# A change to a kernel

A Trainium2 kernel in Tile for eight cores. Each change is traced through the code before it is run; then its result is given, and at the end why.

## The inputs

From the reference program:

~~~python
kernel_name = 'mk_seq_preln_d1_jaxref_r4_b929b8'
~~~

The reference program's inputs, by name, type and shape, before any split over the cores:

~~~text
L0_attn_x: bfloat16 [4, 2048, 256]
L0_attn_W_in: bfloat16 [1024, 256]
L0_attn_conv_w: bfloat16 [512, 1, 4]
L0_attn_conv_b: bfloat16 [512]
L0_attn_W_x: bfloat16 [33, 512]
L0_attn_W_dt: bfloat16 [512, 1]
L0_attn_b_dt: bfloat16 [512]
L0_attn_A_log: bfloat16 [16]
L0_attn_D: bfloat16 [512]
L0_attn_W_out: bfloat16 [256, 512]
L0_ffn_w1_w: bfloat16 [1024, 256]
L0_ffn_w1_s: bfloat16 [1024]
L0_ffn_w2_w: bfloat16 [1024, 256]
L0_ffn_w2_s: bfloat16 [1024]
L0_ffn_h1_w: bfloat16 [1024, 1024]
L0_ffn_h1_s: bfloat16 [1024]
L0_ffn_h2_w: bfloat16 [1024, 1024]
L0_ffn_h2_s: bfloat16 [1024]
L0_ffn_w3_w: bfloat16 [256, 1024]
L0_ffn_w3_s: bfloat16 [256]
~~~

## The kernel

This version passes the check below.

~~~python
import concourse.bass as bass
import concourse.tile as tile
from concourse import mybir
from concourse.masks import make_identity
BF = mybir.dt.bfloat16
F32 = mybir.dt.float32
ALU = mybir.AluOpType
ACTF = mybir.ActivationFunctionType
ENG = mybir.EngineType
CORES = [list(range(8))]
CHUNKS = (256, 512, 512, 512, 256)
TM = max(CHUNKS)
STARTS = tuple(sum(CHUNKS[:i]) for i in range(len(CHUNKS)))
def input_shard_spec():
    eight = ("core_a", "core_b", "hbm")
    return {
        "L0_ffn_w1_w": (eight, None),
        "L0_ffn_w1_s": (eight,),
        "L0_ffn_w2_w": (eight, None),
        "L0_ffn_w2_s": (eight,),
        "L0_ffn_h1_w": (eight, None),
        "L0_ffn_h1_s": (eight,),
        "L0_ffn_h2_w": (eight, None),
        "L0_ffn_h2_s": (eight,),
        "L0_ffn_w3_w": (eight, None),
        "L0_ffn_w3_s": (eight,),
        "L0_attn_W_out": (eight, None),
        "L0_attn_W_dt": ("hbm", None),
        "L0_attn_b_dt": ("hbm",),
        "L0_attn_D": ("hbm",),
    }
def kernel(tc, ins, outs):
    nc = tc.nc
    out = outs[0]
    x = ins["L0_attn_x"]
    pid = nc.partition_id()
    half = pid % 2
    batch = pid // 2
    with (
        tc.sbuf_pool(name="const", bufs=1) as cp,
        tc.sbuf_pool(name="work", bufs=2) as wp,
        tc.sbuf_pool(name="scan", bufs=2) as sp,
        tc.psum_pool(name="pmisc", bufs=5) as pm,
        tc.psum_pool(name="py", bufs=1) as py,
        tc.tile_pool(name="dram", bufs=2, space=bass.MemoryType.DRAM) as dp,
    ):
        ident = cp.tile([128, 128], BF, name="ident")
        mhalf = cp.tile([128, 4], F32, name="mhalf")
        wn = cp.tile([128, 6, 256], BF, name="wn")
        wx = cp.tile([33, 4, 128], BF, name="wx")
        cw = cp.tile([128, 4, 4], BF, name="cw")
        cb = cp.tile([128, 4], BF, name="cb")
        wdt = cp.tile([33, 256], BF, name="wdt")
        bdt = cp.tile([128, 2], BF, name="bdt")
        alog = cp.tile([128, 16], BF, name="alog")
        dsk = cp.tile([128, 2], BF, name="dsk")
        aneg = cp.tile([128, 16], F32, name="aneg")
        winT = cp.tile([128, 2, 6, 128], BF, name="winT")
        wxT = cp.tile([128, 4, 33], BF, name="wxT")
        cwf = cp.tile([128, 4, 4], F32, name="cwf")
        cbf = cp.tile([128, 4], F32, name="cbf")
        bdtf = cp.tile([128, 2], F32, name="bdtf")
        dskf = cp.tile([128, 2], F32, name="dskf")
        cdiag = cp.tile([128, 4, 4, 128], BF, name="cdiag")
        ddiag = cp.tile([128, 2, 128], BF, name="ddiag")
        state = cp.tile([128, 32, 2], F32, name="state")
        warm = cp.tile([128, 1], F32, name="warm")
        halo = cp.tile([128, 4, 4], BF, name="halo")
        xts = {}
        own = half * 256
        oth = 256 - half * 256
        def load_x(c):
            T, t0 = CHUNKS[c], STARTS[c]
            xt = wp.tile([128, TM // 128, 256], BF, name="xt", tag="xt")
            nc.sync.dma_start(
                out=xt[:, : T // 128, :],
                in_=x[bass.ds(batch, 1), t0 : t0 + T, :].rearrange("o (j p) d -> p (o j) d", p=128),
            )
            xts[c] = xt
        WSPEC = (
            ("w1", 128, 256, "yall"),
            ("w2", 128, 256, "yc"),
            ("W_out", 32, 512, "yy"),
            ("h1", 128, 1024, "hh0"),
            ("h2", 128, 1024, "g1"),
            ("w3", 32, 1024, "wnat"),
        )
        wnat = {}
        sc5 = cp.tile([128, 5], BF, name="sc5")
        scf = cp.tile([128, 5], F32, name="scf")
        def setup_loads():
            nc.vector.memset(sc5[:], 0.0)
            nc.vector.memset(wdt[:], 0.0)
            nc.vector.memset(mhalf[:], -0.5)
            nc.vector.memset(state[:], 0.0)
            nc.vector.memset(warm[:], 0.0)
            make_identity(nc, ident[:])
            load_x(0)
            w_in = ins["L0_attn_W_in"]
            for i, off in enumerate((own, oth, 512 + half * 256)):
                nc.sync.dma_start(
                    out=wn[:, 2 * i : 2 * i + 2, :],
                    in_=w_in[bass.ds(off, 256), :].rearrange("(k p) c -> p k c", p=128),
                )
            for nm, rows, cols, tag in WSPEC:
                t = wp.tile([128, 1024], BF, name="wnat", tag=tag, bufs=1)
                src = ins["L0_attn_W_out" if nm == "W_out" else f"L0_ffn_{nm}_w"]
                nc.sync.dma_start(out=t[:rows, :cols], in_=src[:, :])
                wnat[nm] = t
            nc.sync.dma_start(out=bdt[:], in_=ins["L0_attn_b_dt"][:].rearrange("(k p) -> p k", p=128))
            load_x(1)
            for i, off in enumerate((own, oth)):
                nc.gpsimd.dma_start(
                    out=cw[:, 2 * i : 2 * i + 2, :],
                    in_=ins["L0_attn_conv_w"][bass.ds(off, 256), :, :].rearrange("(k p) o t -> p k (o t)", p=128),
                )
                nc.scalar.dma_start(
                    out=wx[:, 2 * i : 2 * i + 2, :],
                    in_=ins["L0_attn_W_x"][:, bass.ds(off, 256)].rearrange("r (k p) -> r k p", p=128),
                )
            nc.scalar.activation(warm[:], warm[:], ACTF.Silu)
        def late_loads():
            for i, off in enumerate((own, oth)):
                nc.gpsimd.dma_start(
                    out=cb[:, 2 * i : 2 * i + 2],
                    in_=ins["L0_attn_conv_b"][bass.ds(off, 256)].rearrange("(k p) -> p k", p=128),
                )
            for j, (nm, rows) in enumerate((("w1", 128), ("w2", 128), ("h1", 128), ("h2", 128), ("w3", 32))):
                nc.gpsimd.dma_start(out=sc5[:rows, j : j + 1], in_=ins[f"L0_ffn_{nm}_s"][:].unsqueeze(1))
            nc.gpsimd.dma_start(out=wdt[32:33, :], in_=ins["L0_attn_W_dt"][:, :].rearrange("e o -> o e"))
            nc.gpsimd.dma_start(out=dsk[:], in_=ins["L0_attn_D"][:].rearrange("(k p) -> p k", p=128))
            nc.gpsimd.dma_start(out=alog[:], in_=ins["L0_attn_A_log"][:].unsqueeze(0).to_broadcast([128, 16]))
        def setup_weights():
            for g in range(2):
                for k in range(2):
                    pt = pm.tile([128, 3, 128], BF, name="pt", tag="m")
                    for j in range(3):
                        nc.tensor.transpose(pt[:, j, :], wn[:, 3 * g + j, 128 * k : 128 * k + 128], ident[:])
                    nc.scalar.copy(winT[:, k, 3 * g : 3 * g + 3, :], pt[:])
        def setup_wx():
            pt = pm.tile([128, 4, 64], BF, name="pt", tag="m")
            for j in range(4):
                nc.tensor.transpose(pt[:, j, :33], wx[:, j, :], ident[:33, :33])
            nc.scalar.copy(wxT[:], pt[:, :, :33])
        def setup_conv():
            nc.vector.tensor_copy(cwf[:], cw[:])
            for e in range(4):
                for k in range(4):
                    nc.vector.tensor_scalar_mul(cdiag[:, e, k, :], ident[:], cwf[:, e, k : k + 1])
            nc.vector.tensor_copy(cbf[:], cb[:])
            nc.vector.tensor_copy(bdtf[:], bdt[:])
        def setup_d():
            nc.vector.tensor_copy(dskf[:], dsk[:])
            for e in range(2):
                nc.vector.tensor_scalar_mul(ddiag[:, e, :], ident[:], dskf[:, e : e + 1])
        def setup_a():
            nc.scalar.activation(aneg[:], alog[:], ACTF.Exp)
            nc.scalar.mul(aneg[:], aneg[:], -1.0)
        NW1, NH, NW3, NWO = 256, 1024, 256, 128
        o_w1, o_w2, o_wo = 0, NW1, 2 * NW1
        o_h1 = 2 * NW1 + NWO
        o_h2 = o_h1 + NH
        o_w3 = o_h2 + NH
        NTOT = o_w3 + NW3
        wall = cp.tile([128, 8, NTOT], BF, name="wall")
        def weights():
            wmine = wp.tile([128, NTOT], BF, name="wmine", tag="oall", bufs=1)
            nc.vector.tensor_copy(scf[:], sc5[:])
            offs = {"w1": o_w1, "w2": o_w2, "W_out": o_wo, "h1": o_h1, "h2": o_h2, "w3": o_w3}
            scol = {"w1": 0, "w2": 1, "h1": 2, "h2": 3, "w3": 4}
            for nm, rows, cols, _ in WSPEC:
                t = wnat[nm]
                if nm in scol:
                    j = scol[nm]
                    nc.vector.tensor_scalar_mul(t[:rows, :cols], t[:rows, :cols], scf[:rows, j : j + 1])
                else:
                    nc.vector.tensor_scalar_mul(t[:rows, :cols], t[:rows, :cols], 0.5)
                nb = cols // 128
                pt = pm.tile([128, nb, rows], BF, name="pt", tag="m")
                for j in range(nb):
                    nc.tensor.transpose(pt[:, j, :], t[:rows, 128 * j : 128 * j + 128], ident[:rows, :rows])
                off = offs[nm]
                nc.vector.tensor_copy(wmine[:, off : off + nb * rows].rearrange("p (j r) -> p j r", r=rows), pt[:])
                yield
            with tc.collective(replica_groups=CORES, shared_outs=[wall[:]], sems=1) as cc:
                (recv,) = cc.sems
                cc.remote_dma_broadcast_einops(wall[:], wmine[:], remote_sem=recv, repeat="R p f -> S p R f")
                cc.wait_inc(recv, 16, acquire=[wall[:]])
        def ln_stats(src):
            n = len(src)
            st = wp.tile([128, 4, 6], F32, name="lnst", tag="lnst")
            mv = wp.tile([128, 4, 2], F32, name="lnmv", tag="lnmv")
            rs = wp.tile([128, 4, 1], F32, name="lnrs", tag="lnrs")
            p = src[0].shape[0]
            for j in range(n):
                nc.vector.bn_stats(st[:p, j, :], src[j])
            for j in range(n):
                nc.vector.bn_aggr(mv[:p, j, :], st[:p, j, :])
            nc.vector.tensor_scalar_add(rs[:p, :n, :], mv[:p, :n, 1:2], 1e-5)
            return mv, rs
        def ln_pow(st, src):
            rs, p, n = st[1], src[0].shape[0], len(src)
            nc.gpsimd.tensor_tensor(rs[:p, :n, :], rs[:p, :n, :], mhalf[:p, :n].unsqueeze(2), ALU.pow)
        def ln_norm(src, dst, st):
            mv, rs = st
            p = src[0].shape[0]
            for j in range(len(src)):
                nc.vector.tensor_scalar(dst[j], src[j], mv[:p, j, 0:1], rs[:p, j, :], ALU.subtract, ALU.mult)
        class A:
            def __init__(self, c):
                self.c, self.T = c, CHUNKS[c]
            def stats(self):
                n = self.T // 128
                xt = xts.pop(self.c)
                self.src = [xt[:, j, :] for j in range(n)]
                self.st = ln_stats(self.src)
            def pow(self):
                ln_pow(self.st, self.src)
            def norm(self):
                T, n = self.T, self.T // 128
                xn = wp.tile([128, TM // 128, 256], BF, name="xn", tag="xn", bufs=1)
                ln_norm(self.src, [xn[:, j, :] for j in range(n)], self.st)
                self.xnT = wp.tile([128, 2, TM], BF, name="xnT", tag="xnT")
                pt = pm.tile([128, 2, TM], BF, name="pt", tag="m")
                for j in range(n):
                    for k in range(2):
                        nc.tensor.transpose(
                            pt[:, k, 128 * j : 128 * j + 128], xn[:, j, 128 * k : 128 * k + 128], ident[:]
                        )
                nc.scalar.copy(self.xnT[:, :, :T], pt[:, :, :T])
            def inproj(self):
                T = self.T
                self.xpad = xpad = wp.tile([128, 4, TM + 4], BF, name="xpad", tag="xpad", bufs=1)
                if self.c == 0:
                    nc.vector.memset(xpad[:, :, 0:4], 0.0)
                else:
                    nc.scalar.copy(xpad[:, :, 0:4], halo[:])
                for e in range(4):
                    pp = pm.tile([128, TM], F32, name="pp", tag="m")
                    for k in range(2):
                        nc.tensor.matmul(
                            pp[:, :T], lhsT=winT[:, k, e, :], rhs=self.xnT[:, k, :T], start=k == 0, stop=k == 1
                        )
                    nc.scalar.copy(xpad[:, e, 4 : T + 4], pp[:, :T])
                nc.scalar.copy(halo[:], xpad[:, :, T : T + 4])
            def conv(self):
                T = self.T
                self.xc = wp.tile([128, 4, TM], BF, name="xc", tag="xc")
                for e in range(4):
                    pp = pm.tile([128, TM], F32, name="pp", tag="m")
                    for k in range(4):
                        nc.tensor.matmul(
                            pp[:, :T],
                            lhsT=cdiag[:, e, k, :],
                            rhs=self.xpad[:, e, k + 1 : k + 1 + T],
                            start=k == 0,
                            stop=k == 3,
                        )
                    nc.scalar.activation(self.xc[:, e, :T], pp[:, :T], ACTF.Silu, bias=cbf[:, e : e + 1])
            def ssm_(self):
                T = self.T
                ps = pm.tile([33, TM], F32, name="ps", tag="m")
                for e in range(4):
                    nc.tensor.matmul(
                        ps[:, :T], lhsT=wxT[:, e, :], rhs=self.xc[:, e, :T], start=e == 0, stop=e == 3
                    )
                self.ssm = ssm = wp.tile([33, TM], BF, name="ssm", tag="ssm")
                nc.scalar.copy(ssm[:, :T], ps[:, :T])
                self.bcd = dp.tile([32, T], BF, name="bcd", tag="bcd")
                nc.sync.dma_start(out=self.bcd[:, :], in_=ssm[0:32, :T])
                self.bb, self.cc = [], []
                self.bcast(0)
            def dt_(self):
                T, ssm = self.T, self.ssm
                self.dt = wp.tile([128, 2, TM + 2], BF, name="dt", tag="dt")
                nc.vector.memset(self.dt[:, :, 0:2], 1e30)
                for e in range(2):
                    pp = pm.tile([128, TM], F32, name="pp", tag="m")
                    nc.tensor.matmul(
                        pp[:, :T], lhsT=wdt[:, 128 * e : 128 * e + 128], rhs=ssm[:, :T], start=True, stop=True
                    )
                    nc.scalar.activation(self.dt[:, e, 2 : T + 2], pp[:, :T], ACTF.Softplus, bias=bdtf[:, e : e + 1])
            def bcast(self, q):
                T = self.T
                for lst, nm, r in ((self.bb, "bb", 4 * q), (self.cc, "cc_", 16 + 4 * q)):
                    dst = wp.tile([128, 4, TM], BF, name=nm, tag=nm, bufs=6 if nm == "bb" else 5)
                    nc.sync.dma_start(
                        out=dst[:, :, :T],
                        in_=self.bcd[r : r + 4, :].unsqueeze(0).to_broadcast([128, 4, T]),
                    )
                    lst.append(dst)
            def dtx_(self):
                T = self.T
                self.dtx = wp.tile([128, 2, TM], BF, name="dtx", tag="dtx")
                nc.vector.tensor_tensor(
                    self.dtx[:, :, :T], self.dt[:, :, 2 : T + 2], self.xc[:, 0:2, :T], ALU.mult
                )
        class S:
            def __init__(self, a):
                self.a, self.c, self.T = a, a.c, a.T
                self.av, self.hv = {}, {}
            def exps(self, i):
                T = self.T
                t = sp.tile([128, 4 * (TM + 2)], BF, name="a", tag="a", bufs=5)
                for d in range(2):
                    nc.scalar.activation(
                        t[:, 2 * d * (T + 2) : 2 * (d + 1) * (T + 2)].rearrange("p (e t) -> p e t", e=2),
                        self.a.dt[:, :, : T + 2],
                        ACTF.Exp,
                        scale=aneg[:, 2 * i + d : 2 * i + d + 1],
                    )
                self.av[i] = t
            def rows(self, i):
                return self.hv[i][:, : 4 * (self.T + 2)].rearrange("p (d e t) -> p d e t", d=2, e=2)
            def head(self, i):
                self.hv[i] = sp.tile([128, 4 * (TM + 2)], BF, name="h", tag="h", bufs=4)
                nc.gpsimd.tensor_copy(
                    self.rows(i)[:, :, :, 0:2].rearrange("p d e t -> p (d e) t"),
                    state[:, 4 * i : 4 * i + 4, :],
                )
            def yinit(self):
                T, a = self.T, self.a
                self.yp = yp = py.tile([128, 2, TM], F32, name="yp", tag="yp")
                for e in range(2):
                    for k in range(2):
                        nc.tensor.matmul(
                            yp[:, e, :T], lhsT=winT[:, k, 4 + e, :], rhs=a.xnT[:, k, :T], start=k == 0, stop=False
                        )
                    nc.tensor.matmul(yp[:, e, :T], lhsT=ddiag[:, e, :], rhs=a.xc[:, e, :T], start=False, stop=False)
            def scan(self, i, mid=None, split=False):
                T, q, r = self.T, i // 2, 2 * (i % 2)
                a, h, v = self.av.pop(i), self.hv[i], self.rows(i)
                nc.vector.tensor_tensor(
                    v[:, :, :, 2 : T + 2],
                    self.a.bb[q][:, r : r + 2, :T].unsqueeze(2).to_broadcast([128, 2, 2, T]),
                    self.a.dtx[:, :, :T].unsqueeze(1).to_broadcast([128, 2, 2, T]),
                    ALU.mult,
                )
                if mid and not split:
                    mid()
                cuts = (0, 2, 4) if split else (0, 4)
                for r0, r1 in zip(cuts, cuts[1:]):
                    w = slice(r0 * (T + 2), r1 * (T + 2))
                    nc.vector.tensor_tensor_scan(h[:, w], a[:, w], h[:, w], 0.0, ALU.mult, ALU.add)
                    if mid and split and r0 == 0:
                        mid()
            def outc(self, i, mid=None, dve=False):
                T, q, r = self.T, i // 2, 2 * (i % 2)
                v = self.rows(i)
                if STARTS[self.c] + T < 2048:
                    nc.gpsimd.tensor_copy(
                        state[:, 4 * i : 4 * i + 4, 1:2],
                        v[:, :, :, T + 1 : T + 2].rearrange("p d e t -> p (d e) t"),
                    )
                for d in range(2):
                    eng = nc.vector if dve and d else nc.gpsimd
                    eng.tensor_tensor(
                        v[:, d, :, 2 : T + 2],
                        v[:, d, :, 2 : T + 2],
                        self.a.cc[q][:, r + d, :T].unsqueeze(1).to_broadcast([128, 2, T]),
                        ALU.mult,
                    )
                    if mid and d == 0:
                        mid()
            def dsum(self, i):
                T, v = self.T, self.rows(i)
                for e in range(2):
                    for d in range(2):
                        nc.tensor.matmul(
                            self.yp[:, e, :T], lhsT=ident[:], rhs=v[:, d, e, 2 : T + 2], start=False, stop=(i == 7 and d == 1)
                        )
                self.hv.pop(i)
            def gate_act(self):
                T = self.T
                self.th = wp.tile([128, 2, TM], F32, name="th", tag="th", bufs=1)
                nc.scalar.activation(self.th[:, :, :T], self.yp[:, :, :T], ACTF.Tanh, scale=0.5)
            def gate_mul(self):
                T, ts = self.T, self.T // 8
                self.yy = wp.tile([128, 8, 2, ts], BF, name="yy", tag="yy", bufs=1)
                for e in range(2):
                    nc.vector.scalar_tensor_tensor(
                        self.yy[:, :, e, :],
                        self.th[:, e, :T].rearrange("p (s i) -> p s i", s=8),
                        1.0,
                        self.yp[:, e, :T].rearrange("p (s i) -> p s i", s=8),
                        ALU.add,
                        ALU.mult,
                    )
        class F:
            def __init__(self, s, tag="px"):
                self.c, self.T, self.yy, self.tag = s.c, s.T, s.yy, tag
                self.ts, self.nt = self.T // 8, self.T // 2
                self.nm, self.rows = max(1, self.nt // 128), min(128, self.nt)
            def send(self):
                ts, pid_ = self.ts, pid
                self.yall = wp.tile([128, 8, 2, ts], BF, name="yall", tag="yall", bufs=1)
                with tc.collective(replica_groups=CORES, shared_outs=[self.yall[:]], sems=1) as cc:
                    (recv,) = cc.sems
                    inc = cc.remote_dma_broadcast_einops(
                        self.yall[:].rearrange("p r k i -> p (r k i)"),
                        self.yy[:].rearrange("p s k i -> p (s k i)"),
                        remote_sem=recv,
                        rearrange="R p (S f) -> S p (R f)",
                    )
                    cc.wait_inc(recv, inc, acquire=[self.yall[:]])
                t0 = STARTS[self.c]
                self.xr = wp.tile([128, TM // 256, 256], BF, name="xr", tag="xr")
                for b in range(4):
                    p0, m = (b * ts) % 128, (b * ts) // 128
                    nc.sync.dma_start(out=self.xr[p0 : p0 + ts, m, :], in_=x[b, bass.ds(t0 + pid * ts, ts), :])
            def outproj(self):
                nt, rows = self.nt, self.rows
                yv = self.yall[:].rearrange("p (b h) k i -> p b h k i", h=2)
                yc = wp.tile([128, 4, 256], BF, name="yc", tag="yc", bufs=1)
                for r in range(4):
                    nc.vector.tensor_copy(
                        yc[:, r, :nt].rearrange("p (b i) -> p b i", b=4), yv[:, :, r // 2, r % 2, :]
                    )
                self.px = px = py.tile([128, TM // 256, 256], F32, name="px", tag=self.tag)
                for m in range(self.nm):
                    for r in range(4):
                        nc.tensor.matmul(
                            px[:rows, m, :],
                            lhsT=yc[:, r, 128 * m : 128 * m + rows],
                            rhs=wall[:, :, o_wo + 32 * r : o_wo + 32 * r + 32],
                            start=r == 0 and m == 0,
                            stop=False,
                            skip_group_check=True,
                        )
                    nc.tensor.matmul(
                        px[:rows, m, :],
                        lhsT=ident[:rows, :rows],
                        rhs=self.xr[:rows, m, :],
                        start=False,
                        stop=True,
                        skip_group_check=True,
                    )
            def stats(self):
                self.src = [self.px[: self.rows, m, :] for m in range(self.nm)]
                self.st = ln_stats(self.src)
            def pow(self):
                ln_pow(self.st, self.src)
            def norm(self):
                nt, rows = self.nt, self.rows
                xn = wp.tile([128, TM // 256, 256], BF, name="xn2", tag="xn2", bufs=1)
                ln_norm(self.src, [xn[:rows, m, :] for m in range(self.nm)], self.st)
                self.zT = wp.tile([128, 2, 256], BF, name="zT", tag="zT", bufs=1)
                pt = pm.tile([128, 2, 256], BF, name="ptf", tag="m")
                for m in range(self.nm):
                    for k in range(2):
                        nc.tensor.transpose(
                            pt[:, k, 128 * m : 128 * m + rows],
                            xn[:rows, m, 128 * k : 128 * k + 128],
                            ident[:rows, :rows],
                        )
                nc.scalar.copy(self.zT[:, :, :nt], pt[:, :, :nt])
            def glu(self):
                nt = self.nt
                self.sg = wp.tile([128, 8, 256], BF, name="sg", tag="hh0", bufs=1)
                self.z2 = wp.tile([128, 8, 256], BF, name="z2", tag="g1", bufs=1)
                for o in range(0, 8, 2):
                    for dst, off in ((self.sg, o_w1), (self.z2, o_w2)):
                        pz = pm.tile([128, 2, 256], F32, name="pz", tag="m")
                        for q in range(2):
                            for k in range(2):
                                nc.tensor.matmul(
                                    pz[:, q, :nt],
                                    lhsT=wall[:, o + q, off + 128 * k : off + 128 * k + 128],
                                    rhs=self.zT[:, k, :nt],
                                    start=k == 0,
                                    stop=k == 1,
                                )
                        if dst is self.sg:
                            nc.scalar.activation(dst[:, o : o + 2, :nt], pz[:, :, :nt], ACTF.Silu)
                        else:
                            nc.scalar.copy(dst[:, o : o + 2, :nt], pz[:, :, :nt])
            def gmul(self):
                v = slice(0, 8)
                nc.vector.tensor_tensor(
                    self.z2[:, v, : self.nt], self.z2[:, v, : self.nt], self.sg[:, v, : self.nt], ALU.mult
                )
                self.src_ = self.z2
            def hid(self, l):
                nt, off = self.nt, (o_h1, o_h2)[l]
                dst = wp.tile([128, 8, 256], BF, name=f"hh{l}", tag=("hh0", "g1")[l], bufs=1)
                for o2 in range(4):
                    pz = pm.tile([128, 2, 256], F32, name="pz", tag="m")
                    for q in range(2):
                        for k in range(8):
                            nc.tensor.matmul(
                                pz[:, q, :nt],
                                lhsT=wall[:, 2 * o2 + q, off + 128 * k : off + 128 * k + 128],
                                rhs=self.src_[:, k, :nt],
                                start=k == 0,
                                stop=k == 7,
                            )
                    nc.scalar.activation(dst[:, 2 * o2 : 2 * o2 + 2, :nt], pz[:, :, :nt], ACTF.Gelu)
                    yield
                self.src_ = dst
            def w3(self):
                rows, nm = self.rows, self.nm
                for m in range(nm):
                    for k in range(8):
                        nc.tensor.matmul(
                            self.px[:rows, m, :],
                            lhsT=self.src_[:, k, 128 * m : 128 * m + rows],
                            rhs=wall[:, :, o_w3 + 32 * k : o_w3 + 32 * k + 32],
                            start=False,
                            stop=k == 7,
                            skip_group_check=True,
                        )
                self.osend = wp.tile([128, nm, 256], BF, name="osend", tag="osend", bufs=1)
                nc.scalar.copy(self.osend[:rows], self.px[:rows, :nm, :])
            def finish(self):
                nm, ts, T = self.nm, self.ts, self.T
                oall = wp.tile([128, 8, nm, 256], BF, name="oall", tag="oall", bufs=1)
                with tc.collective(replica_groups=CORES, shared_outs=[oall[:]], sems=1) as cc:
                    (recv,) = cc.sems
                    inc = cc.remote_dma_broadcast_einops(
                        oall[:].rearrange("p r m d -> p r (m d)"),
                        self.osend[:].rearrange("p m d -> p (m d)"),
                        remote_sem=recv,
                        repeat="R p f -> S p R f",
                    )
                    cc.wait_inc(recv, inc, acquire=[oall[:]])
                t0 = STARTS[self.c]
                for b in range(4):
                    p0, m = (b * ts) % 128, (b * ts) // 128
                    nc.sync.dma_start(
                        out=out[b, t0 : t0 + T, :].rearrange("(r i) d -> i r d", r=8),
                        in_=oall[p0 : p0 + ts, :, m, :],
                    )
        def run(gen, k=None):
            while k is None or k > 0:
                try:
                    next(gen)
                except StopIteration:
                    return
                if k is not None:
                    k -= 1
        n = len(CHUNKS)
        with tc.manual_schedule():
            setup_loads()
            a = A(0)
            a.stats()
            a.pow()
            late_loads()
            setup_weights()
            a.norm()
            setup_conv()
            setup_wx()
            a.inproj()
            a.conv()
            w = weights()
            run(w, 3)
            a.ssm_()
            run(w, 3)
            for q in (1, 2, 3):
                a.bcast(q)
            setup_d()
            a.dt_()
            run(w)
            a.dtx_()
            s = S(a)
            setup_a()
            s.head(0)
            for i in range(3):
                s.exps(i)
            f_old = s_old = None
            for c in range(n - 1):
                more = c + 2 < n
                nxt = A(c + 1)
                f = None
                if f_old:
                    f_old.w3()
                s.head(1)
                s.scan(0)
                if s_old:
                    s_old.outc(7)
                if s_old:
                    s_old.dsum(7)
                    s_old.gate_act()
                s.exps(3)
                nxt.stats()
                s.head(2)
                s.scan(1, s_old.gate_mul if s_old else None)
                if s_old:
                    f = F(s_old)
                def mid1():
                    nxt.pow()
                    if f:
                        f.send()
                s.outc(0, mid1)
                s.yinit()
                s.dsum(0)
                s.exps(4)
                nxt.norm()
                if f:
                    f.outproj()
                s.head(3)
                s.scan(2, f.stats if f else None, split=True)
                s.outc(1, f.pow if f else None)
                if f_old:
                    f_old.finish()
                if more:
                    load_x(c + 2)
                nxt.inproj()
                s.exps(5)
                s.dsum(1)
                if f:
                    f.norm()
                s.head(4)
                s.scan(3)
                s.outc(2)
                nxt.conv()
                s.dsum(2)
                if f:
                    f.glu()
                s.head(5)
                s.scan(4)
                if f:
                    f.gmul()
                s.outc(3)
                nxt.ssm_()
                nxt.dt_()
                s.dsum(3)
                s.exps(6)
                s.exps(7)
                ns = S(nxt)
                ns.exps(0)
                if f:
                    g1 = f.hid(0)
                    run(g1, 2)
                nxt.bcast(1)
                s.head(6)
                s.scan(5)
                s.outc(4)
                s.dsum(4)
                nxt.dtx_()
                if f:
                    run(g1)
                ns.exps(1)
                nxt.bcast(2)
                s.head(7)
                s.scan(6)
                s.outc(5)
                s.dsum(5)
                if f:
                    g2 = f.hid(1)
                    run(g2, 2)
                nxt.bcast(3)
                ns.head(0)
                s.scan(7)
                s.outc(6)
                s.dsum(6)
                if f:
                    run(g2)
                ns.exps(2)
                s_old, s, f_old = s, ns, f
            f_old.w3()
            s_old.outc(7, dve=True)
            s_old.dsum(7)
            s_old.gate_act()
            s.exps(3)
            s.head(1)
            s.scan(0)
            f_old.finish()
            s.head(2)
            s.scan(1, s_old.gate_mul)
            f = F(s_old)
            f.send()
            s.outc(0)
            s.outc(1)
            s.yinit()
            s.dsum(0)
            s.dsum(1)
            s.exps(4)
            s.head(3)
            s.scan(2)
            f.outproj()
            s.head(4)
            s.scan(3, f.stats, split=True)
            f.pow()
            s.outc(2)
            s.dsum(2)
            s.exps(5)
            s.exps(6)
            f.norm()
            f.glu()
            s.head(5)
            s.scan(4)
            s.outc(3)
            s.dsum(3)
            s.exps(7)
            s.head(6)
            s.scan(5)
            f.gmul()
            s.outc(4)
            s.dsum(4)
            g1 = f.hid(0)
            run(g1, 1)
            s.head(7)
            s.scan(6)
            s.outc(5)
            s.dsum(5)
            run(g1, 1)
            s.scan(7)
            s.outc(6)
            s.dsum(6)
            run(g1, 1)
            s.outc(7, dve=True)
            run(g1)
            s.dsum(7)
            s.gate_act()
            s.gate_mul()
            g = F(s, "yp")
            g.send()
            g2 = f.hid(1)
            run(g2, 2)
            g.outproj()
            g.stats()
            g.pow()
            run(g2)
            f.w3()
            g.norm()
            f.finish()
            g.glu()
            g.gmul()
            run(g.hid(0))
            run(g.hid(1))
            g.w3()
            g.finish()
~~~

## The check

Each version is built for the chip and then run in the instruction-level simulator with its race detector on. The run must end, and the outputs must be finite and agree with the reference within bounds. A version can fail by a data race, a semaphore race, a deadlock, NaN or inf, wrong values, a read of memory that it has not written, or a refusal by the build. The simulator fills memory that was never written with NaN and refuses most reads of bytes that still belong to an earlier tile. Tile gives a tile its slot at its first write; tiles of one tag take their slots in the order in which the code first writes them, while other ready work may be reordered; a deadlock over slots is found when the kernel is built.

## Change 1, to the kernel above

~~~diff
--- before.py
+++ after.py
@@ -8,7 +8,7 @@
 ACTF = mybir.ActivationFunctionType
 ENG = mybir.EngineType
 CORES = [list(range(8))]
-CHUNKS = (256, 512, 512, 512, 256)
+CHUNKS = (384, 512, 512, 384, 256)
 TM = max(CHUNKS)
 STARTS = tuple(sum(CHUNKS[:i]) for i in range(len(CHUNKS)))
 def input_shard_spec():
@@ -83,7 +83,7 @@
             ("W_out", 32, 512, "yy"),
             ("h1", 128, 1024, "hh0"),
             ("h2", 128, 1024, "g1"),
-            ("w3", 32, 1024, "wnat"),
+            ("w3", 32, 1024, "th"),
         )
         wnat = {}
         sc5 = cp.tile([128, 5], BF, name="sc5")
@@ -107,7 +107,6 @@
                 src = ins["L0_attn_W_out" if nm == "W_out" else f"L0_ffn_{nm}_w"]
                 nc.sync.dma_start(out=t[:rows, :cols], in_=src[:, :])
                 wnat[nm] = t
-            nc.sync.dma_start(out=bdt[:], in_=ins["L0_attn_b_dt"][:].rearrange("(k p) -> p k", p=128))
             load_x(1)
             for i, off in enumerate((own, oth)):
                 nc.gpsimd.dma_start(
@@ -118,6 +117,8 @@
                     out=wx[:, 2 * i : 2 * i + 2, :],
                     in_=ins["L0_attn_W_x"][:, bass.ds(off, 256)].rearrange("r (k p) -> r k p", p=128),
                 )
+            for j, (nm, rows) in enumerate((("w1", 128), ("w2", 128), ("h1", 128))):
+                nc.scalar.dma_start(out=sc5[:rows, j : j + 1], in_=ins[f"L0_ffn_{nm}_s"][:].unsqueeze(1))
             nc.scalar.activation(warm[:], warm[:], ACTF.Silu)
         def late_loads():
             for i, off in enumerate((own, oth)):
@@ -125,11 +126,21 @@
                     out=cb[:, 2 * i : 2 * i + 2],
                     in_=ins["L0_attn_conv_b"][bass.ds(off, 256)].rearrange("(k p) -> p k", p=128),
                 )
-            for j, (nm, rows) in enumerate((("w1", 128), ("w2", 128), ("h1", 128), ("h2", 128), ("w3", 32))):
-                nc.gpsimd.dma_start(out=sc5[:rows, j : j + 1], in_=ins[f"L0_ffn_{nm}_s"][:].unsqueeze(1))
+            for j, (nm, rows) in enumerate((("h2", 128), ("w3", 32))):
+                nc.gpsimd.dma_start(out=sc5[:rows, j + 3 : j + 4], in_=ins[f"L0_ffn_{nm}_s"][:].unsqueeze(1))
             nc.gpsimd.dma_start(out=wdt[32:33, :], in_=ins["L0_attn_W_dt"][:, :].rearrange("e o -> o e"))
+            nc.gpsimd.dma_start(out=bdt[:], in_=ins["L0_attn_b_dt"][:].rearrange("(k p) -> p k", p=128))
             nc.gpsimd.dma_start(out=dsk[:], in_=ins["L0_attn_D"][:].rearrange("(k p) -> p k", p=128))
             nc.gpsimd.dma_start(out=alog[:], in_=ins["L0_attn_A_log"][:].unsqueeze(0).to_broadcast([128, 16]))
+        def scale_weights():
+            nc.gpsimd.tensor_copy(scf[:], sc5[:])
+            for nm, rows, cols, _ in WSPEC:
+                t = wnat[nm]
+                if nm == "W_out":
+                    nc.gpsimd.tensor_scalar_mul(t[:rows, :cols], t[:rows, :cols], 0.5)
+                else:
+                    j = ("w1", "w2", "h1", "h2", "w3").index(nm)
+                    nc.gpsimd.tensor_scalar_mul(t[:rows, :cols], t[:rows, :cols], scf[:rows, j : j + 1])
         def setup_weights():
             for g in range(2):
                 for k in range(2):
@@ -165,16 +176,9 @@
         wall = cp.tile([128, 8, NTOT], BF, name="wall")
         def weights():
             wmine = wp.tile([128, NTOT], BF, name="wmine", tag="oall", bufs=1)
-            nc.vector.tensor_copy(scf[:], sc5[:])
             offs = {"w1": o_w1, "w2": o_w2, "W_out": o_wo, "h1": o_h1, "h2": o_h2, "w3": o_w3}
-            scol = {"w1": 0, "w2": 1, "h1": 2, "h2": 3, "w3": 4}
             for nm, rows, cols, _ in WSPEC:
                 t = wnat[nm]
-                if nm in scol:
-                    j = scol[nm]
-                    nc.vector.tensor_scalar_mul(t[:rows, :cols], t[:rows, :cols], scf[:rows, j : j + 1])
-                else:
-                    nc.vector.tensor_scalar_mul(t[:rows, :cols], t[:rows, :cols], 0.5)
                 nb = cols // 128
                 pt = pm.tile([128, nb, rows], BF, name="pt", tag="m")
                 for j in range(nb):
@@ -190,22 +194,25 @@
             n = len(src)
             st = wp.tile([128, 4, 6], F32, name="lnst", tag="lnst")
             mv = wp.tile([128, 4, 2], F32, name="lnmv", tag="lnmv")
-            rs = wp.tile([128, 4, 1], F32, name="lnrs", tag="lnrs")
+            rs = wp.tile([128, 4, 2], F32, name="lnrs", tag="lnrs")
             p = src[0].shape[0]
             for j in range(n):
                 nc.vector.bn_stats(st[:p, j, :], src[j])
             for j in range(n):
                 nc.vector.bn_aggr(mv[:p, j, :], st[:p, j, :])
-            nc.vector.tensor_scalar_add(rs[:p, :n, :], mv[:p, :n, 1:2], 1e-5)
+            nc.vector.tensor_scalar_add(rs[:p, :n, 0:1], mv[:p, :n, 1:2], 1e-5)
             return mv, rs
         def ln_pow(st, src):
-            rs, p, n = st[1], src[0].shape[0], len(src)
-            nc.gpsimd.tensor_tensor(rs[:p, :n, :], rs[:p, :n, :], mhalf[:p, :n].unsqueeze(2), ALU.pow)
+            mv, rs = st
+            p, n = src[0].shape[0], len(src)
+            nc.gpsimd.tensor_tensor(rs[:p, :n, 0:1], rs[:p, :n, 0:1], mhalf[:p, :n].unsqueeze(2), ALU.pow)
+            nc.gpsimd.tensor_tensor(rs[:p, :n, 1:2], mv[:p, :n, 0:1], rs[:p, :n, 0:1], ALU.mult)
+            nc.gpsimd.tensor_scalar_mul(rs[:p, :n, 1:2], rs[:p, :n, 1:2], -1.0)
         def ln_norm(src, dst, st):
-            mv, rs = st
+            rs = st[1]
             p = src[0].shape[0]
             for j in range(len(src)):
-                nc.vector.tensor_scalar(dst[j], src[j], mv[:p, j, 0:1], rs[:p, j, :], ALU.subtract, ALU.mult)
+                nc.scalar.activation(dst[j], src[j], ACTF.Identity, bias=rs[:p, j, 1:2], scale=rs[:p, j, 0:1])
         class A:
             def __init__(self, c):
                 self.c, self.T = c, CHUNKS[c]
@@ -298,7 +305,7 @@
         class S:
             def __init__(self, a):
                 self.a, self.c, self.T = a, a.c, a.T
-                self.av, self.hv = {}, {}
+                self.av, self.hv, self.shared = {}, {}, set()
             def exps(self, i):
                 T = self.T
                 t = sp.tile([128, 4 * (TM + 2)], BF, name="a", tag="a", bufs=5)
@@ -313,11 +320,20 @@
             def rows(self, i):
                 return self.hv[i][:, : 4 * (self.T + 2)].rearrange("p (d e t) -> p d e t", d=2, e=2)
             def head(self, i):
-                self.hv[i] = sp.tile([128, 4 * (TM + 2)], BF, name="h", tag="h", bufs=4)
+                self.hv[i] = sp.tile([128, 4 * (TM + 2)], BF, name="h", tag="h", bufs=5)
                 nc.gpsimd.tensor_copy(
                     self.rows(i)[:, :, :, 0:2].rearrange("p d e t -> p (d e) t"),
                     state[:, 4 * i : 4 * i + 4, :],
                 )
+            def share(self, i):
+                T, q, r = self.T, i // 2, 2 * (i % 2) + 1
+                nc.gpsimd.tensor_tensor(
+                    self.rows(i)[:, 1, :, 2 : T + 2],
+                    self.a.bb[q][:, r, :T].unsqueeze(1).to_broadcast([128, 2, T]),
+                    self.a.dtx[:, :, :T],
+                    ALU.mult,
+                )
+                self.shared.add(i)
             def yinit(self):
                 T, a = self.T, self.a
                 self.yp = yp = py.tile([128, 2, TM], F32, name="yp", tag="yp")
@@ -330,10 +346,11 @@
             def scan(self, i, mid=None, split=False):
                 T, q, r = self.T, i // 2, 2 * (i % 2)
                 a, h, v = self.av.pop(i), self.hv[i], self.rows(i)
+                m = 1 if i in self.shared else 2
                 nc.vector.tensor_tensor(
-                    v[:, :, :, 2 : T + 2],
-                    self.a.bb[q][:, r : r + 2, :T].unsqueeze(2).to_broadcast([128, 2, 2, T]),
-                    self.a.dtx[:, :, :T].unsqueeze(1).to_broadcast([128, 2, 2, T]),
+                    v[:, :m, :, 2 : T + 2],
+                    self.a.bb[q][:, r : r + m, :T].unsqueeze(2).to_broadcast([128, m, 2, T]),
+                    self.a.dtx[:, :, :T].unsqueeze(1).to_broadcast([128, m, 2, T]),
                     ALU.mult,
                 )
                 if mid and not split:
@@ -390,7 +407,8 @@
             def __init__(self, s, tag="px"):
                 self.c, self.T, self.yy, self.tag = s.c, s.T, s.yy, tag
                 self.ts, self.nt = self.T // 8, self.T // 2
-                self.nm, self.rows = max(1, self.nt // 128), min(128, self.nt)
+                self.nm = 1 if self.nt <= 128 else 2
+                self.rows = self.nt // self.nm
             def send(self):
                 ts, pid_ = self.ts, pid
                 self.yall = wp.tile([128, 8, 2, ts], BF, name="yall", tag="yall", bufs=1)
@@ -406,7 +424,7 @@
                 t0 = STARTS[self.c]
                 self.xr = wp.tile([128, TM // 256, 256], BF, name="xr", tag="xr")
                 for b in range(4):
-                    p0, m = (b * ts) % 128, (b * ts) // 128
+                    p0, m = (b * ts) % self.rows, (b * ts) // self.rows
                     nc.sync.dma_start(out=self.xr[p0 : p0 + ts, m, :], in_=x[b, bass.ds(t0 + pid * ts, ts), :])
             def outproj(self):
                 nt, rows = self.nt, self.rows
@@ -421,7 +439,7 @@
                     for r in range(4):
                         nc.tensor.matmul(
                             px[:rows, m, :],
-                            lhsT=yc[:, r, 128 * m : 128 * m + rows],
+                            lhsT=yc[:, r, rows * m : rows * m + rows],
                             rhs=wall[:, :, o_wo + 32 * r : o_wo + 32 * r + 32],
                             start=r == 0 and m == 0,
                             stop=False,
@@ -449,7 +467,7 @@
                 for m in range(self.nm):
                     for k in range(2):
                         nc.tensor.transpose(
-                            pt[:, k, 128 * m : 128 * m + rows],
+                            pt[:, k, rows * m : rows * m + rows],
                             xn[:rows, m, 128 * k : 128 * k + 128],
                             ident[:rows, :rows],
                         )
@@ -503,15 +521,17 @@
                     for k in range(8):
                         nc.tensor.matmul(
                             self.px[:rows, m, :],
-                            lhsT=self.src_[:, k, 128 * m : 128 * m + rows],
+                            lhsT=self.src_[:, k, rows * m : rows * m + rows],
                             rhs=wall[:, :, o_w3 + 32 * k : o_w3 + 32 * k + 32],
                             start=False,
                             stop=k == 7,
                             skip_group_check=True,
                         )
                 self.osend = wp.tile([128, nm, 256], BF, name="osend", tag="osend", bufs=1)
+                if rows < 128:
+                    nc.vector.memset(self.osend[rows:], 0.0)
                 nc.scalar.copy(self.osend[:rows], self.px[:rows, :nm, :])
-            def finish(self):
+            def finish(self, engs=(nc.sync,) * 4):
                 nm, ts, T = self.nm, self.ts, self.T
                 oall = wp.tile([128, 8, nm, 256], BF, name="oall", tag="oall", bufs=1)
                 with tc.collective(replica_groups=CORES, shared_outs=[oall[:]], sems=1) as cc:
@@ -525,8 +545,8 @@
                     cc.wait_inc(recv, inc, acquire=[oall[:]])
                 t0 = STARTS[self.c]
                 for b in range(4):
-                    p0, m = (b * ts) % 128, (b * ts) // 128
-                    nc.sync.dma_start(
+                    p0, m = (b * ts) % self.rows, (b * ts) // self.rows
+                    engs[b].dma_start(
                         out=out[b, t0 : t0 + T, :].rearrange("(r i) d -> i r d", r=8),
                         in_=oall[p0 : p0 + ts, :, m, :],
                     )
@@ -545,6 +565,7 @@
             a.stats()
             a.pow()
             late_loads()
+            scale_weights()
             setup_weights()
             a.norm()
             setup_conv()
@@ -554,18 +575,18 @@
             w = weights()
             run(w, 3)
             a.ssm_()
-            run(w, 3)
             for q in (1, 2, 3):
                 a.bcast(q)
             setup_d()
             a.dt_()
-            run(w)
+            run(w, 3)
             a.dtx_()
             s = S(a)
             setup_a()
             s.head(0)
             for i in range(3):
                 s.exps(i)
+            run(w)
             f_old = s_old = None
             for c in range(n - 1):
                 more = c + 2 < n
@@ -612,6 +633,7 @@
                 s.head(4)
                 s.scan(3)
                 s.outc(2)
+                s.share(4)
                 nxt.conv()
                 s.dsum(2)
                 if f:
@@ -635,6 +657,7 @@
                 s.head(6)
                 s.scan(5)
                 s.outc(4)
+                s.share(6)
                 s.dsum(4)
                 nxt.dtx_()
                 if f:
@@ -729,4 +752,4 @@
             run(g.hid(0))
             run(g.hid(1))
             g.w3()
-            g.finish()
+            g.finish((nc.sync, nc.scalar, nc.gpsimd, nc.sync))
~~~

### Trace

1. The diff, hunk by hunk.
- `CHUNKS` becomes (384, 512, 512, 384, 256), sum 2048. STARTS become 0, 384, 896, 1408, 1792.
- w3's raw weights move from tag `wnat` to tag `th`.
- The `bdt` load moves from sync to gpsimd in `late_loads`. Scales w1, w2, h1 load on scalar, h2 and w3 on gpsimd (columns 3, 4).
- `scale_weights` is new: gpsimd fills `scf` and scales the six raw tiles in place. `weights()` loses that work.
- `lnrs` becomes [128,4,2]. `ln_pow` forms -mean·rstd on gpsimd, and `ln_norm` runs on ScalarE as Identity.
- `h` goes from 4 to 5 buffers. `share` is new, and `scan` takes `m`.
- `F`: `rows = nt // nm`; `xr`, matmul, transpose and output indices use `rows`; tail rows of `osend` get a memset.
- `finish` takes a tuple of engines.
- The main body places `scale_weights`, moves `run(w)`, and adds `share(4)` and `share(6)`.

2. Does the new shape index correctly? T=384 gives ts=48, nt=192, nm=2, rows=96. For b=0..3, b·ts = 0, 48, 96, 144, so (p0, m) = (0,0), (48,0), (0,1), (48,1); this tiles both 96-row blocks. T=512 gives rows=128, m=0,0,1,1; T=256 gives nm=1, rows=128. `yc` column b·48+i is cut at 96·m, matching `xr`, the transposes and `w3`. The output view `(r i) d -> i r d` with r=8 has i=48, matching `oall[p0 : p0 + ts, :, m, :]`. In `A`, 384 is three 128-token blocks; `load_x` writes `xt[:, :3, :]` and `stats` reads n=3. The indices agree.

3. Does `px` still accumulate correctly with 96 rows? The first matmul (r=0, m=0) has `start=True`. The Trainium skill's PSUM page says it clears the bits of the whole bank over the written quadrants, here 0-2. The m=1 block writes the same quadrants at other columns, finds clear bits and overwrites. Later r, the identity residual and `w3` add. `px` is [2,256] fp32, one bank. No other group opens in that bank, so the sums hold.

4. Is anything unwritten sent? `osend` is sent with all 128 partitions. `nc.scalar.copy(self.osend[:rows], ...)` covers 0-95 and `nc.vector.memset(self.osend[rows:], 0.0)` covers 96-127, beginning on a quadrant. `xr` is read only at `[:rows]`, and all four b writes fill it. `zT`, `sg`, `z2` are written and read up to nt=192. In `w3`, `src_[:, k, 96:192]` lies inside that range. No NaN source.

5. Is the weight chain in order? `scale_weights` follows `late_loads`, so all five `sc5` columns have their loads: `enumerate` gives 0-2 on scalar and `j + 3` gives 3, 4. The memset of all `sc5` precedes them in the code, and Tile orders the DMA writes after it. The index in ("w1","w2","h1","h2","w3") matches these columns; W_out gets 0.5. Operands are SBUF, so GpSimd can reach them. `weights()` then transposes scaled tiles. `run(w, 3)` twice covers six yields, and the last `run(w)` emits the collective. First use of `wall` is `outproj` at c=1, after it.
`bdt` is now loaded before `setup_conv` reads it, since `late_loads` comes first.

6. Can tag `th` or the others deadlock? The w3 tile (2,048 B) is first written in `setup_loads` and last read by the sixth transpose, during the second `run(w, 3)`. `gate_act` first writes `th` in the loop. `wmine` in `oall` is last read by the collective before the loop; `finish` comes later. The gpsimd scaling waits on loads and on the `sc5` memset, which wait on no engine work behind it. No cycle.

7. Is the normalisation right and legal? `rs[...,0]` is var+eps, then its power -0.5. `rs[...,1]` is mv mean times that, then times -1. Identity gives rs·x − mean·rs, the old formula. Bias and scale are [p,1] fp32 SBUF operands, which ScalarE takes; its source may be PSUM `px`. GpSimd touches only `mv` and `rs`, in SBUF. The gpsimd chain reads the same partitions it wrote, hence the same Q7 core, and Tile adds its waits.

8. Can the move to ScalarE stall the queue in a cycle? In the loop `nxt.norm` follows `exps(4)`. It waits for `nxt.pow`, emitted within `outc(0)` behind `scan(0)`. Scan 0 needs `exps(0)` from earlier. `f.norm` follows `exps(5)` and waits for `f.pow`, after `outc(1)`, whose scans need exps 1 and 2. `exps(5)` reuses the slot of `exps(0)`, freed by `scan(0)`. In the tail `f.pow` precedes `outc(2)` and `f.norm` follows `exps(6)`, whose slot is freed by `scan(1)`. `lnrs` has two slots, and stats two tiles later follow the earlier norm. No cycle.

9. Does `share` write the right bytes at the right time? `head(4)` runs before `scan(3)`, so `hv[4]` exists at `share(4)`; `head(6)` runs before `scan(5)`, so `hv[6]` exists at `share(6)`. Share writes d=1 with bb row 2·0+1 of q=2 or q=3, the row that the old broadcast gave d=1. `scan` then writes d=0 with `m = 1`, and the scan instruction reads both halves plus head's columns 0:2. Tile tracks the gpsimd write to the DVE read. bb q=2, 3 come from the earlier bcasts; `dtx` is still held. In the tail `shared` stays empty and m=2. bb's six slots: `bcast(2)` of the next chunk needs this chunk's q=0, `bcast(3)` needs q=1, both consumed by then; share touches only q=2 and q=3.

10. Does SBUF fit? Bytes per partition, rounded to 32.
- const: `wall` 8·2944·2 = 47104; `cdiag` 4096; `wn` 3072; `winT` 3072; `wx` 1024; `wdt` 512; `ddiag` 512; `wxT` 288; `ident` 256; `state` 256; small tiles 544. Total 60736.
- work: xt 4096; yall, yc, yy 6144; hh0, g1 8192; oall 8192; ln 320; xn 2048; xnT 4096; xpad 4128; xc 8192; ssm 2048; dt 4160; bb 24576; cc_ 20480; dtx 4096; th 4096; xr 2048; xn2, zT, osend 3072. Total 109984.
- scan: a 5·4128 = 20640, h the same: 41280.
Sum 212000 against about 208 KiB (about 212,800 usable), so about 800 bytes remain. The former total was 209920. Any hidden constants of the builder also had to fit before, though only within about 3,000 bytes. The printed sum fits; this is the narrow point. PSUM stays 5+2+1 = 8 banks.

11. `engs=(nc.sync,) * 4` is evaluated in the class body, where the enclosing `nc` is visible. The last `finish` uses three issuers on disjoint rows of `out`, each after the acquire of `oall`. Same dtype as the sync store that needs no cast. The remote sends into `yall` use 192 B pieces for ts=48; recv waits on the returned `inc`. No printed line breaks this.

12. Weighing: no definite fault. The riskiest new access is `share`'s write into half of `h`, closed by `head` preceding it and by `m = 1 if i in self.shared else 2`. Residual risk is the SBUF margin of about 800 bytes, which would show as a build refusal. The forecast is a pass.

Verdict before the run: it passes the check (chance of passing: 78 in 100).

### Result

The version passed the check.

## Why change 1 passed

A near version read memory that it had not written, or went out of bounds:

~~~text
concourse.bass_interp.WorkerFailure: Worker process crashed during simulation: 1 (exit code 1), 3 (exit code 1)
Worker 1 raised RuntimeError: Attempt to read data for sbuf tensor osend_1138 (id: 146) accessed memory that's partially uninitialized
(The other workers' errors are in this exception's `raised`, and on stderr.)
~~~

From that version to this one:

~~~diff
--- before.py
+++ after.py
@@ -529,4 +529,6 @@
                         )
                 self.osend = wp.tile([128, nm, 256], BF, name="osend", tag="osend", bufs=1)
+                if rows < 128:
+                    nc.vector.memset(self.osend[rows:], 0.0)
                 nc.scalar.copy(self.osend[:rows], self.px[:rows, :nm, :])
             def finish(self, engs=(nc.sync,) * 4):
~~~

At T=384 a block of tokens no longer fills the partitions: nt=192, nm=2 and rows=96. `nc.scalar.copy(self.osend[:rows], self.px[:rows, :nm, :])` then writes partitions 0-95 only, while `finish` broadcasts `self.osend[:]` whole, 128 partitions. The line that keeps this right is `nc.vector.memset(self.osend[rows:], 0.0)` under `if rows < 128:`; it writes 96-127, and with the copy every byte sent has a writer.

The near version differs in those two lines alone. Its workers 1 and 3 crashed, and worker 1 reported a read of `osend_1138` as "partially uninitialized". The message names the tensor but not the reading instruction; in the printed code the only reader of `osend` is the broadcast in `finish`. The rule that decides the case comes from the check and the message: a read of bytes never written by a `repeat=` broadcast such as this one is refused.

Before the change CHUNKS held only 256 and 512, so rows was 128 and the copy covered the tile.

The output stores read `oall[p0 : p0 + ts, :, m, :]`, at T=384 partitions 0-95, so without the memset the stray rows would not reach `out`; on a chip that is not run.

The other new accesses hold too: `share` writes the d=1 half after `head`, and `m = 1 if i in self.shared else 2` keeps the scan's own product off it.

The trace in hindsight. Step 4 decided the case: it found that all 128 partitions of `osend` are sent and that the memset writes 96-127. The closing step ranked `share` as the riskiest access, with a sound reason, though the near version broke at `osend`.

False in step 7: "GpSimd touches only `mv` and `rs`"; the pow also reads `mhalf`, which is in SBUF too. False in step 8: "`f.pow`, after `outc(1)`"; in the loop it is passed as `mid` and runs after the d=0 half of `outc(1)`, before d=1. Neither alters the finding.

The SBUF sum recounts to 212000, with about 800 bytes left, and the pass settles that doubt for the build. No step rested on omitted lines.

To carry over. To carry over: when a tile's row count drops below 128 after a change of chunk size, compare the partitions written with those that each whole-tile send reads; in broadcasts like those of this kernel (`repeat=`, `rearrange=`), every sent partition needs a writer, even where the receiver ignores it.
